# Multi-head graph attention followed by a normalised-adjacency propagation with row normalisation

A Trainium2 kernel in raw Bass, and a series of changes to it. Each change is traced through the code, then its result is given.

PE forms the sequence products in two halves of eight heads, and the vector engine moves them from PSUM into SEQ, S1 and S2. S1 is turned, stored to s1_rows in DRAM and loaded back head by head as a broadcast row in S1B. For each head and each of 16 tiles, ScalarE or the vector engine compares S1B with S2, `masked` combines the result with the adjacency mask, and PE sums the weighted values in two alternating groups of four PSUM banks. Later stages apply the output weights, the normalised adjacency and the normalisations, and a flag can choose a general softmax path. Every engine runs its own instruction list, ordered against the others by named semaphores; the vector engine and GpSimd also order themselves by an `own` counter.

## The inputs

The reference program's inputs, by name, type and shape:

~~~text
x: float32 [2048, 512]
adj: float32 [2048, 2048]
L0_gnn_W_seq: float32 [512, 512]
L0_gnn_a1: float32 [32]
L0_gnn_a2: float32 [32]
L0_gnn_W_out: float32 [512, 512]
L0_gnn_b_out: float32 [512]
~~~

## The kernel

This version passes the check below. Parts that the changes do not touch are left out, as marked.

~~~python
import numpy as np
import concourse.bass as bass
from concourse import mybir
from contextlib import ExitStack
def gat_then_normalised_adjacency(nc, x, adj, w_seq, a1, a2, w_out, b_out, x_t, adj_t, adj_p, adj_tp, out, s1_rows, seq_copy):
    f32, bf16, f16 = mybir.dt.float32, mybir.dt.bfloat16, mybir.dt.float16
    i8, i32, f8 = mybir.dt.int8, mybir.dt.int32, mybir.dt.float8e4
    ALU, ACT, AX = mybir.AluOpType, mybir.ActivationFunctionType, mybir.AxisListType
    P = 128
    N, D = x.shape
    NT = N // P
    H = 16
    DH = D // H
    DV = DH + 1
    KC = D // P
    SLOPE = 0.2
    MASKED = -65500.0
    EPS = 1e-5
    TINY = 1e-30
    TOP = 2.0 ** 15
    XS = 2.0 ** 11
    ZS = 2.0 ** 4
    SPREAD = 11.0
    CLAMP = 20.0
    NG = 16
    NQ = 4
    NE = 4
    NS = 4
    NC = 4
    NP = 6
    LAG = 5
    NZ = 4
    OWN = (1, 4, 6, 9, 12, 14)
    IB = 4
    NB = NT // IB
    HH = H // 2
    DD = D // 2
    SEQ_BANK = (0, 1, 4, 5)
    NH2 = 2 * HH
    LATE = 4
    PE_S1, PE_TR, PE_TOP = 20, 21, 22
    S1_AT, EXP_AT, HIGH_AT = 9, 10, 12
    EARLY_Z = {13: 2, 14: 3}
    EARLY = (0, 1, 2)
    TOPS_AT = {3: (0, 0, 4), 7: (0, 4, 4), 11: (0, 8, 4), 15: (0, 12, 4), 20: (1, 0, 4), 23: (1, 4, 4), 28: (1, 8, 4), 30: (1, 12, 3)}
    ROW_HEAD, LONE_HEAD = 2, 5
    LONE_AT = 500
    OWNS = ((0, 1, 4, 6, 9, 12, 14),) + (OWN,) * (H - 1)
    ACTS = [[j for j in range(NT) if j not in o] for o in OWNS]
    ZBASE = [sum(len(a) for a in ACTS[:h]) for h in range(H + 1)]
    DBASE = [sum(len(o) for o in OWNS[:h]) for h in range(H + 1)]
    ZTILES = [h * NT + j for h in range(H) for j in ACTS[h]]
    NA = 4
    GT = 4
    AT_PREP, AT_EVAC, AT_HIGH, AT_LOW, AT_HID = 4, 7, 8, 11, 13
    AT_LOWS = 9
    assert (4 * (IB - 1) + 3) * (DV + 1) <= 512 and 2 * NB == 8
    ctx = ExitStack()
    with ctx:
        def sb(name, shape, dt):
            return ctx.enter_context(nc.sbuf_tensor(name, shape, dt))
        def sem(name):
            return ctx.enter_context(nc.semaphore(name))
        MT = sb("MT", [P, NT, N], i8)
        MT8 = MT[:, :, :].bitcast(f8)
        MT32 = MT[:, :, :].bitcast(i32)
        SEQ = sb("SEQ", [P, NT, H, DV], f32)
        X1 = SEQ[:, :, :, :].rearrange("p t h d -> p t (h d)")
        RG = sb("RG", [P, 8192], f32)
# ... lines 70 to 72 left out
        XH = RG[:, :].bitcast(f16).rearrange("p (l t d) -> p l t d", l=2, t=NT)
        RZ = sb("RZ", [P, 8192], f32)
        ZH = RZ[:, :].bitcast(f16).rearrange("p (l t d) -> p l t d", l=2, t=NT)
        Z = RZ[:, 0:2048].bitcast(i8).rearrange("p (s n) -> p s n", s=NZ)
        Z32 = RZ[:, 0:2048].bitcast(i32).rearrange("p (s n) -> p s n", s=NZ)
        ZD = RZ[:, 2048:3072].bitcast(i8).rearrange("p (s n) -> p s n", s=2)
        ZD32 = RZ[:, 2048:3072].bitcast(i32).rearrange("p (s n) -> p s n", s=2)
        S1B = [RZ[:, 6144:8192], RZ[:, 4096:6144]]
        WS = [RZ[:, 6144:6144 + KC * (DD + NH2)].rearrange("p (k d) -> p k d", k=KC),
              RZ[:, 4096:4096 + KC * (DD + 2 * NH2)].rearrange("p (k d) -> p k d", k=KC)]
        WO = RZ[:, 6144:8192].rearrange("p (k d) -> p k d", k=KC)
# ... lines 84 to 86 left out
        PNW = NT * 6 * (DV + 1) // 2
        RP = sb("RP", [P, 3 * NT * P], f32)
        def operands(h):
            w = DV + 1 if h == ROW_HEAD else DV
            o = (h % 2) * PNW
            return RP[:, o:o + NT * 3 * w].bitcast(f16).rearrange("p (t c d) -> p t c d", t=NT, c=6)
        o = 2 * PNW
        TN = RP[:, o:o + 2 * NT * DV].rearrange("p (t c d) -> p t c d", t=NT, c=2)
        TB = TN.rearrange("p (b i) c d -> p b i (c d)", i=IB)
        ND = TN[:, :, 1, :]
        o += 2 * NT * DV
        V2 = RP[:, o:o + NT * 2 * DV].rearrange("p (t e d) -> p t e d", t=NT, e=2)
        RQ = sb("RQ", [P, NQ * NT * P // 2], f32)
        VMT = RP[:, o + NT * 2 * DV:o + NT * 2 * DV + NT * H].rearrange("p (t h) -> p t h", t=NT)
        XT = [m.rearrange("p (k i) -> p k i", k=KC)
              for m in (RZ[:, 0:2048], RZ[:, 2048:4096], RQ[:, 0:2048], RQ[:, 2048:4096])]
        WPR = RP[:, 2048:4096].rearrange("p (a k h d) -> p a k h d", a=2, k=KC, h=HH)
        S2P = RP[:, :].bitcast(bf16).rearrange("p (u t i) -> p u t i", u=NP, t=NT)
        S2Q = RQ[:, :].bitcast(bf16).rearrange("p (u t i) -> p u t i", u=NQ, t=NT)
        def panel(t):
            if t < NQ:
                return S2Q[:, t]
            if t < NQ + NP:
                return S2P[:, t - NQ]
            return S2Q[:, t - NQ - NP] if t < 2 * NQ + NP else S2P[:, t - 2 * NQ - NP]
        W5 = sb("W5", [P, 4, D], f32)
        BB = W5[:, 0, :]
# ... lines 114 to 119 left out
        AR = sb("AR", [1, 2 * DH], f32)
        mone = sb("mone", [P, 1], f32)
        ones = sb("ones", [P, P], bf16)
        TAB = sb("TAB", [P, 5, H, NT], f32)
        S1, S2, EE, FF, RHO = (TAB[:, i] for i in range(5))
        VC = sb("VC", [P, 3, H], f32)
        VM, C2, N2 = (VC[:, i, :] for i in range(3))
        RV = sb("RV", [P, H], f32)
        red = sb("red", [P, 2, 3 * HH], f32)
        TOPS = sb("TOPS", [3 * HH, 2], f32)
        TOPB = sb("TOPB", [3 * HH, 2, P], f32)
        LONE = sb("LONE", [P, NT], bf16)
        LONES = sb("LONES", [P, 1], bf16)
        WID = sb("WID", [P, 4], f32)
        FLAG = sb("FLAG", [P, 1], mybir.dt.int32)
        S2B, SCO, ADJ, WT = (RG[:, i * N:(i + 1) * N] for i in range(4))
        onesf, S2C, NEGM, RES = RP[:, 0:P], RP[:, P:P + NT], RP[:, P + NT:P + NT + 1], RP[:, 2 * P:2 * P + NT * DV].rearrange("p (t d) -> p t d", t=NT)
        CS = sb("CS", [P, NT], f32)
        ROW = sb("ROW", [P, NT], f32)
        DINV = sb("DINV", [P, NT], f32)
        DSX = sb("DSX", [P, NT], f32)
        DSZ = sb("DSZ", [P, NT], f32)
        RD = sb("RD", [P, NT], f32)
        AV = sb("AV", [P, 2, DH], f32)
# ... lines 144 to 149 left out
        PS = ctx.enter_context(nc.psum_tensor("bank", [P, 8, 512], f32))
# ... lines 151 to 251 left out
            def __init__(self, s):
                self.s, self.n, self.made = s, 0, 0
            def mark(self, ins):
                ins.then_inc(self.s, 1)
                self.n = self.n + 1
                self.made = self.made + 1
            def wait(self, eng):
                eng.wait_ge(self.s, self.n)
            def enter(self, i, start, per):
                self.base, self.start, self.per, self.made = self.n, start, per, 0
                self.n = i * per + (self.base - start * per)
            def leave(self, end):
                assert self.made == self.per
                self.n = self.base + (end - self.start) * self.per
        block = ctx.enter_context(nc.Block())
        DS = bass.ds
        def wide(h, e):
            d = DV + 1 if h == ROW_HEAD else DV
            u = h % 2
            v = PS[:, u * NB:(u + 1) * NB, 0:(IB - 1) * 4 * d]
            return v.rearrange("p b (i e c) -> p b i e c", i=IB - 1, e=2)[:, :, :, e, :]
        def narrow(h, lo, hi):
            d = DV + 1 if h == ROW_HEAD else DV
            u = h % 2
            o = (IB - 1) * 4 * d
            return PS[:, u * NB:(u + 1) * NB, o + lo * d:o + hi * d]
        def rows(m):
            return m.rearrange("p (b i) d -> p b i d", i=IB)
        def s1_row_there(engine, h):
            if h == 0:
                engine.wait_ge(s1b_first, 16 * NS)
            else:
                engine.wait_ge(s1b_in[h % 2], ((h + 1) // 2) * 16 * NS)
        @block.sync
        def _(sp):
            def load_x(g):
                sp.dma_start(XT[g], x_t[:, g * GT * P:(g + 1) * GT * P].rearrange("(k p) i -> p k i", p=P)).then_inc(x_in[g], 16)
            def load_adj(t):
                if t >= NA:
                    sp.wait_ge(adj_cast, t - NA + 1)
                sp.dma_start(adj_f[:, t % NA, :], adj_t[t * P:(t + 1) * P, :]).then_inc(adj_in[t % NA], 16)
            def load_s1(h, q):
                i = slice(q * (N // NS), (q + 1) * (N // NS))
                sp.dma_start(S1B[h % 2][:, i], s1_rows[h:h + 1, i].broadcast_to([P, N // NS])).then_inc(s1b_in[h % 2], 16)
            def store_s1(e):
                sp.wait_ge(s1T_sb, e + 1)
                sp.dma_start(s1_rows.rearrange("h (t p) -> (h t) p", p=P)[e * P:(e + 1) * P, :], s1T[:, e, :]).then_inc(s1_stored, 16)
            def store_seq(e, q):
                ts = slice(q * (NT // NC), (q + 1) * (NT // NC))
                sp.dma_start(seq_copy.rearrange("p (t h d) -> p t h d", t=NT, h=H)[:, ts, e * HH:(e + 1) * HH, :],
                             SEQ[:, ts, e * HH:(e + 1) * HH, :]).then_inc(seq_stored, 16)
            for lo, hi, landed in ((0, 1, x0_in), (1, 2, x1_in), (2, GT, x_in[0])):
                sp.dma_start(XT[0][:, :, lo * P:hi * P], x_t[:, lo * P:hi * P].rearrange("(k p) i -> p k i", p=P)).then_inc(landed, 16)
                if lo == 0:
                    sp.dma_start(WS[0][:, 2:4, 0:DD], w_seq[2 * P:4 * P, 0:DD].rearrange("(k p) d -> p k d", p=P)).then_inc(wseq_in[1], 16)
            for g in range(1, GT):
                load_x(g)
                load_adj(g - 1)
            sp.dma_start(WS[1][:, :, 0:DD], w_seq.rearrange("(k p) d -> p k d", p=P)[:, :, DD:D]).then_inc(wseq2_in, 16)
            for t in range(GT - 1, NT):
                load_adj(t)
            sp.wait_ge(s1_first, 16)
            sp.wait_ge(seq_ps, 2 * NT)
            for q in range(NS):
                load_s1(1, q)
            for q in range(NC):
                sp.wait_ge(g_ready, 3 * q + 1)
                store_seq(0, q)
            store_s1(1)
            for h in range(2, H):
                sp.wait_ge(z_ready, ZBASE[h - 1])
                for q in range(NS):
                    sp.wait_ge(g_ready, (h - 1) * NT + 3 * q)
                    if h == HH:
                        sp.wait_ge(s1_stored, 16)
                    load_s1(h, q)
                    if h == 3:
                        store_seq(1, q)
            sp.wait_ge(z_ready, ZBASE[H - 1])
            sp.wait_ge(g_ready, (H - 1) * NT)
            for k in range(KC):
                sp.wait_ge(g_ready, (H - 1) * NT + 3 * k)
                sp.dma_start(WO[:, k, :], w_out[k * P:(k + 1) * P, :]).then_inc(wout_in, 16)
            sp.dma_start(BB, b_out.rearrange("(o d) -> o d", o=1).broadcast_to([P, D])).then_inc(bb_in, 16)
            def load_xr(t, u):
                sp.dma_start(xr[:, u, :], x[DS(t * P, P), :]).then_inc(xr_in[u], 16)
            def general_loads():
                sp.wait_ge(hid_done, H)
                sp.wait_ge(g_used, H * NT + NG)
                sp.dma_start(SEQ[:, :, :, :].rearrange("p t h d -> p (t h d)"), seq_copy[:, :]).then_inc(gen_seq_in, 16)
                with sp.Fori(0, H) as h:
                    with sp.Fori(0, NT) as t:
                        sp.wait_ge(gen_scores, h * NT + t + 1)
                        sp.dma_start(ADJ, adj[DS(t * P, P), :]).then_inc(gen_adj_in, 16)
                sp.wait_ge(gen_head, H)
# ... lines 347 to 361 left out
        def _(gp):
# ... lines 363 to 368 left out
            gp.memset(ones[:, :], 1.0).then_inc(consts, 1)
            gp.memset(mhalf[:, :], -0.5).then_inc(consts, 1)
            own.wait(gp)
            for m, one in ((idf, 1.0), (idb, 1.0), (id2, 2.0)):
                gp.affine_select(out=m[:, :], in_=m[:, :], compare_op=ALU.not_equal, fill=one, base=0,
                                 pattern=[[-1, P]], channel_multiplier=1).then_inc(consts, 1)
            gp.wait_ge(wseq2_in, 16)
            gp.wait_ge(wa_ready, 1)
            for a in range(2):
                gp.tensor_tensor(WPR[:, a], WS[1][:, :, 0:DD].rearrange("p k (h d) -> p k h d", d=DH),
                                 AV[:, a, :].unsqueeze(1).unsqueeze(1).broadcast_to([P, KC, HH, DH]), ALU.mult).then_inc(wprod_done, 1)
            gp.wait_ge(s1T_sb, 1)
            gp.dma_start(s1_rows.rearrange("h (t p) -> (h t) p", p=P)[0:P, :], s1T[:, 0, :]).then_inc(s1_first, 16)
            gp.wait_ge(s1_first, 16)
            gp.wait_ge(seq_ps, NT)
            for q in range(NS):
                i = slice(q * (N // NS), (q + 1) * (N // NS))
                gp.dma_start(S1B[0][:, i], s1_rows[0:1, i].broadcast_to([P, N // NS])).then_inc(s1b_first, 16)
            def second_tables():
                hs = slice(HH, H)
                across = lambda m: m[:, hs].unsqueeze(2).broadcast_to([P, HH, NT])
                gp.wait_ge(vc_done, 2)
                own.mark(gp.tensor_tensor(EE[:, hs], S2[:, hs], across(C2), ALU.add))
                own.mark(gp.tensor_tensor(RHO[:, hs], S1[:, hs], across(C2), ALU.add))
                own.wait(gp)
                gp.tensor_scalar(RHO[:, hs], RHO[:, hs], CLAMP, -CLAMP, ALU.min, ALU.max).then_inc(texp_in, 1)
                gp.wait_ge(rv_done, 2)
                gp.wait_ge(texp_out, 2)
                for m in (EE, FF):
                    gp.tensor_tensor(m[:, hs], m[:, hs], across(RV), ALU.mult).then_inc(tables_second, 1)
            second_tables()
            def load_panel(t):
                gp.dma_start(panel(t), adj_p[t]).then_inc(panel_in[t], 16)
            def add_panel(t):
                gp.wait_ge(panel_in[t], 16)
                gp.dma_start(panel(t), adj_tp[t], accum_op=ALU.add).then_inc(panel_sum[t], 16)
            def load_pieces(t, h):
                for q in range(NS):
                    blocks = slice(q * (NT // NS), (q + 1) * (NT // NS))
                    gp.wait_ge(g_ready, h * NT + 3 * q + 1)
                    gp.dma_start(panel(t)[:, blocks, :], adj_p[t][:, blocks, :]).then_inc(panel_in[t], 16)
            def add_pieces(t, h):
                gp.wait_ge(panel_in[t], 16 * NS)
                for q in range(NS):
                    blocks = slice(q * (NT // NS), (q + 1) * (NT // NS))
                    gp.wait_ge(g_ready, h * NT + 3 * q + 1)
                    gp.dma_start(panel(t)[:, blocks, :], adj_tp[t][:, blocks, :], accum_op=ALU.add).then_inc(panel_sum[t], 16)
            def add_diagonal(t, pieces=1):
                gp.wait_ge(panel_sum[t], 16 * pieces)
                diag = panel(t)[:, t, :]
                gp.tensor_tensor(diag, diag, id2[:, :], ALU.add).then_inc(s2_done, 1)
# ... lines 420 to 429 left out
            def x_minus_1(t):
                gp.wait_ge(xr_in[t % 2], (t // 2) * 16 + 16)
                gp.tensor_tensor(xr[:, t % 2, :], xr[:, t % 2, :], mone[:, :].broadcast_to([P, D]), ALU.add).then_inc(xm_done, 1)
            def rstd_of(t, ready, done):
                u = t % 2
                gp.wait_ge(ready, t + 1)
                gp.tensor_tensor(rstd[:, u:u + 1], vps[:, u:u + 1], mhalf[:, 0:1], ALU.pow).then_inc(done, 1)
# ... lines 437 to 460 left out
        def _(pe):
            mm, tr = nc.tensor.matmul, nc.tensor.transpose
            pe.sem_inc(g_used, NG)
            def spread_a():
                pe.wait_ge(onerow_there, 1)
                pe.wait_ge(a_in, 32)
                mm(pb[7][:, 0:2 * DH], onerow[:, :], AR[:, :], start=True, stop=True).then_inc(a_ps, 1)
            def seq_product(n):
                t, e = n % NT, n // NT
                if n == 0:
                    pe.wait_ge(x0_in, 16)
                if n == 1:
                    pe.wait_ge(x1_in, 16)
                if n == 2:
                    pe.wait_ge(x_in[0], 16)
                if e == 0 and t >= GT and t % GT == 0:
                    pe.wait_ge(x_in[t // GT], 16)
                if n == LATE:
                    pe.wait_ge(wa_ready, 1)
                if n == NT:
                    pe.wait_ge(wseq2_in, 16)
                    pe.wait_ge(wa_ready, 2)
                if n >= 4:
                    pe.wait_ge(seq_sb, n - 3)
                w = DD + NH2 * ((t >= LATE) if e == 0 else 1 + (t < LATE))
                for k in range(KC):
                    if n == 0 and k % 2 == 0:
                        pe.wait_ge(wseq_in[k // 2], 16)
                    last = mm(pb[SEQ_BANK[n % 4]][:, 0:w], XT[t // GT][:, k, (t % GT) * P:(t % GT + 1) * P],
                              WS[e][:, k, 0:w], start=(k == 0), stop=(k == KC - 1))
                last.then_inc(seq_ps, 1)
            def score_rows(e, bank):
                pe.wait_ge(seq_sb, 2 * NT if e else NT + LATE)
                tr(bank[:, 0:P], S1[:, e * HH:(e + 1) * HH, :].rearrange("p h t -> p (h t)"), idf[:, :]).then_inc(s1T_ps, 1)
            def turn_tops(e, bank):
                pe.wait_ge(red_done, e + 1)
                tr(bank[0:3 * HH, 0:P], red[:, e, :], idf[:, :]).then_inc(red_ps, 1)
            def spread_tops(e, bank):
                pe.wait_ge(top_sb, e + 1)
                mm(bank[:, 0:3 * HH], TOPB[:, e, :], idf[0:3 * HH, 0:3 * HH], start=True, stop=True).then_inc(top_ps, 1)
            spread_a()
            for n in range(2 * NT):
                seq_product(n)
                if n == PE_S1:
                    pe.wait_ge(consts, 5)
                    score_rows(0, pb[2])
                if n == PE_TR:
                    turn_tops(0, pb[6])
                if n == PE_TOP:
                    spread_tops(0, pb[7])
            pe.wait_ge(seq_sb, 2 * NT - 2)
            def second_half(j):
                if j == 5:
                    pe.wait_ge(seq_sb, 2 * NT)
                    score_rows(1, pb[6])
                    turn_tops(1, pb[4])
                if j == 9:
                    spread_tops(1, pb[5])
            for h in range(H):
# ... lines 520 to 524 left out
                if h == 1:
                    pe.wait_ge(s1T_sb, 2)
                    pe.wait_ge(vc_done, 2)
                if h >= 2:
# ... lines 529 to 551 left out
                if h == LONE_HEAD:
                    pe.wait_ge(lone_done, 1)
                    mm(pb[2 * NB - 1][:, LONE_AT:LONE_AT + 1], ones[:, :], LONES[:, :], start=False, stop=True,
                       skip_group_check=True).then_inc(lone_ps, 1)
            def general_products():
                pe.wait_ge(gen_seq_in, 16)
# ... lines 558 to 577 left out
            def hid_transpose(t, ks):
                if t >= 2:
                    pe.wait_ge(hT_sb, t + 1)
                for k in ks:
                    last = tr(pb[t % 2][:, k * P:(k + 1) * P], X1[:, t, k * P:(k + 1) * P], idf[:, :])
                last.then_inc(hT_ps, 1)
            def out_product(t, ks):
                pe.wait_ge(hT_sb, t + 3 if t >= 2 else t + 1 + 2 * (ks[-1] // (KC - 1)))
                if t >= 2:
                    pe.wait_ge(v_added, t - 1)
                for k in ks:
                    last = mm(pb[2 + t % 2][:, :], hT[:, t % 2, k * P:(k + 1) * P], WO[:, k, :], start=(k == 0), stop=(k == KC - 1))
                if ks[-1] == KC - 1:
                    last.then_inc(o_ps, 1)
            def y_part(j):
                pe.wait_ge(xl_done, j + 1)
                for i in range(NE):
                    for l in range(2):
                        last = mm(pb[NQ + i][:, :], S2Q[:, i, j, :], XH[:, l, j, :],
                                  start=(j == 0 and l == 0), stop=(j == NT - 1 and l == 1))
                    if j == NT - 1:
                        last.then_inc(y_ps, 1)
# ... lines 600 to 616 left out
            def y_product(t, js):
# ... lines 618 to 625 left out
                if js[-1] == NT - 1:
                    last.then_inc(y_ps, 1)
            def o_product(t, js, cols=slice(0, D)):
                if js[0] == 0 and t < 8:
                    pe.wait_ge(yv_done, t + 9)
# ... lines 631 to 656 left out
        def _(sc):
            A = nc.scalar.activation
# ... lines 659 to 661 left out
            def cast_adj(t):
                sc.wait_ge(adj_in[t % NA], (t // NA) * 16 + 16)
                A(MT8[:, t, :], adj_f[:, t % NA, :], ACT.Copy, saturate=False, accum_out=CS[:, t:t + 1]).then_inc(adj_cast, 1)
            def move_s1(e, bank):
                sc.wait_ge(s1T_ps, e + 1)
                A(s1T[:, e, :], bank[:, 0:P], ACT.Copy).then_inc(s1T_sb, 1)
            def exponentials(e):
                hs = slice(e * HH, (e + 1) * HH)
                sc.wait_ge(texp_in, e + 1)
                A(FF[:, hs], EE[:, hs], ACT.Exp, scale=-SLOPE).then_inc(act, 1)
                A(RHO[:, hs], RHO[:, hs], ACT.Exp, scale=1.0 - SLOPE).then_inc(act, 1)
                sc.wait_ge(act, 2 * e + 2)
                A(EE[:, hs], EE[:, hs], ACT.Exp, scale=-1.0).then_inc(texp_out, 1)
            def high_operands(h):
                sc.wait_ge(v2_ready, h * 2 + 2)
                if h >= 2:
                    sc.wait_ge(g_used, NG + (h - 1) * NT)
                if h == 1:
                    sc.wait_ge(wa_ready, 2)
                A(operands(h)[:, :, 0:5:4, 0:DV], V2[:, :, :, :], ACT.Copy).then_inc(hi_ready, 1)
# ... lines 682 to 694 left out
            def step(h, j):
                u, m = h % 2, ZBASE[h] + ACTS[h].index(j)
                if j == ACTS[h][0]:
                    s1_row_there(sc, h)
                if m >= NZ:
                    sc.wait_ge(g_ready, ZTILES[m - NZ] + 1)
                A(Z[:, m % NZ, :], S1B[u], ACT.Sign, bias=S2[:, h, j:j + 1], scale=-1.0).then_inc(z_ready, 1)
            for t in range(NT):
                cast_adj(t)
# ... lines 704 to 725 left out
            low_sums(H - 1)
            def move_hT(t, lo=0, hi=KC, n=None):
                sc.wait_ge(hT_ps, t + 3 if n is None else n)
                if t >= 2:
                    sc.wait_ge(o_ps, t - 1)
                A(hT[:, t % 2, lo * P:hi * P], pb[t % 2][:, lo * P:hi * P], ACT.Copy).then_inc(hT_sb, 1)
            def elu_exp(t):
                sc.wait_ge(v_added, t + 1)
                A(ee[:, t % 2, :], vv[:, t % 2, :], ACT.Exp).then_inc(ex_done, 1)
            def high_x(t):
                sc.wait_ge(x1_done, t + 1)
                A(XH[:, 0, t, :], X1[:, t, 0:D], ACT.Copy, scale=DSX[:, t:t + 1]).then_inc(xh_done, 1)
# ... lines 738 to 765 left out
            def high_z(t):
                sc.wait_ge(y_ps, t + 1)
                A(ZH[:, 0, t, :], pb[(t + NQ) % 8][:, :], ACT.Copy, scale=DSZ[:, t:t + 1]).then_inc(zh_done, 1)
# ... lines 769 to 772 left out
        def _(ve):
            V = nc.vector
# ... lines 775 to 796 left out
            def move_seq(n):
# ... lines 798 to 801 left out
                if n >= LATE:
                    last = V.tensor_copy(TAB[:, 0:2, e * HH:(e + 1) * HH, t], bank[:, DD:DD + NH2].rearrange("p (a h) -> p a h", a=2))
                if NT <= n < NT + LATE:
                    last = V.tensor_copy(TAB[:, 0:2, 0:HH, t], bank[:, DD + NH2:DD + 2 * NH2].rearrange("p (a h) -> p a h", a=2))
                last.then_inc(seq_sb, 1)
            def value_tops(e, t, c):
                ve.wait_ge(seq_sb, e * NT + t + c)
                ts, hs = slice(t, t + c), slice(e * HH, (e + 1) * HH)
                V.tensor_reduce(VMT[:, ts, hs], SEQ[:, ts, hs, 0:DH], AX.X, ALU.max, apply_absolute_value=True).then_inc(vm_done, 1)
            def half(e, m):
                return m[:, e * HH:(e + 1) * HH]
            def tops_of_rows(e):
                ve.wait_ge(vm_done, 4 + 5 * e)
                own.mark(V.tensor_reduce(red[:, e, 0:HH], VMT.rearrange("p t h -> p h t")[:, e * HH:(e + 1) * HH, :], AX.X, ALU.max))
                ve.wait_ge(seq_sb, 2 * NT if e else NT + LATE)
                own.mark(V.tensor_reduce(red[:, e, HH:2 * HH], half(e, S2), AX.X, ALU.max))
                own.wait(ve)
                own.mark(V.tensor_scalar(half(e, S2), half(e, S2), -1.0, None, ALU.mult))
                own.wait(ve)
                V.tensor_reduce(red[:, e, 2 * HH:3 * HH], half(e, S2), AX.X, ALU.max).then_inc(red_done, 1)
            def tops(e, bank):
                ve.wait_ge(red_ps, e + 1)
                own.mark(V.tensor_reduce(TOPS[:, e:e + 1], bank[0:3 * HH, 0:P], AX.X, ALU.max))
                own.wait(ve)
                V.tensor_copy(TOPB[:, e, :], TOPS[:, e:e + 1].broadcast_to([3 * HH, P])).then_inc(top_sb, 1)
            def exponents(e, bank):
                ve.wait_ge(top_ps, e + 1)
                V.tensor_copy(VC[:, :, e * HH:(e + 1) * HH], bank[:, 0:3 * HH].rearrange("p (c h) -> p c h", c=3)).then_inc(vc_done, 1)
                ve.wait_ge(vc_done, e + 1)
                if e == 0:
                    c2b = half(e, C2).unsqueeze(2).broadcast_to([P, HH, NT])
                    own.mark(V.tensor_tensor(half(e, EE), half(e, S2), c2b, ALU.add))
# ... lines 834 to 836 left out
                if e == 0:
                    V.tensor_scalar(half(e, RHO), half(e, RHO), CLAMP, -CLAMP, ALU.min, ALU.max).then_inc(texp_in, 1)
                own.mark(V.tensor_copy(SEQ[:, :, e * HH:(e + 1) * HH, DH], half(e, VM).unsqueeze(1).broadcast_to([P, NT, HH])))
                own.mark(V.reciprocal(half(e, RV), half(e, VM)))
                own.wait(ve)
                V.tensor_scalar(half(e, RV), half(e, RV), TOP, None, ALU.mult).then_inc(rv_done, 1)
            def tables(e):
                ve.wait_ge(rv_done, e + 1)
                rvb = half(e, RV).unsqueeze(2).broadcast_to([P, HH, NT])
                ve.wait_ge(texp_out, e + 1)
                own.mark(V.tensor_tensor(half(e, EE), half(e, EE), rvb, ALU.mult))
                own.mark(V.tensor_tensor(half(e, FF), half(e, FF), rvb, ALU.mult))
                own.wait(ve)
                V.memset(RD[:, :], 1.0).then_inc(tabs_done, 1)
            def prep(h):
                own.wait(ve)
                for e, tab in enumerate((EE, FF)):
                    V.tensor_tensor(V2[:, :, e, :], SEQ[:, :, h, :], tab[:, h, :].unsqueeze(2).broadcast_to([P, NT, DV]),
                                    ALU.mult).then_inc(v2_ready, 1)
            def low_operands(h):
                pn = operands(h)
                ve.wait_ge(hi_ready, h + 1)
                if h == ROW_HEAD:
                    own.mark(V.memset(pn[:, :, :, DV], 0.0))
                    own.wait(ve)
                    own.mark(V.memset(pn[:, :, 4, DV], 1.0))
                own.mark(V.tensor_tensor(pn[:, :, 2:6:3, 0:DV], V2[:, :, :, :], pn[:, :, 0:5:4, 0:DV], ALU.subtract))
                own.wait(ve)
                V.tensor_scalar(pn[:, :, 1:4:2, 0:DV], pn[:, :, 4:6, 0:DV], -1.0, None, ALU.mult).then_inc(pn_ready, 1)
            def whole_sums(h):
                ve.wait_ge(low_sb, 2 * h + 2)
# ... lines 868 to 880 left out
            def degrees(h):
                r = ROW.rearrange("p (b i) -> p b i", i=IB)
                at = (DV + 1) + DV
                V.tensor_copy(r[:, :, 0:IB - 1], wide(h, 0)[:, :, :, at]).then_inc(row_sb, 1)
                V.tensor_copy(r[:, :, IB - 1], narrow(h, 1, 2)[:, :, DV]).then_inc(row_sb, 1)
            def lone_nodes():
                ve.wait_ge(row_sb, 2)
                own.mark(V.tensor_scalar(LONE[:, :], ROW[:, :], 0.0, None, ALU.is_equal))
                own.mark(V.tensor_tensor(DINV[:, :], ROW[:, :], CS[:, :], ALU.add))
                own.wait(ve)
                V.tensor_reduce(LONES[:, :], LONE[:, :], AX.X, ALU.max).then_inc(lone_done, 1)
                own.mark(V.tensor_scalar(ROW[:, :], DINV[:, :], 0.5, 1.0, ALU.mult, ALU.add))
                own.wait(ve)
                V.tensor_scalar(DINV[:, :], ROW[:, :], 1e-30, None, ALU.max).then_inc(deg_done, 1)
            def count_lone():
                ve.wait_ge(lone_ps, 1)
                ve.wait_ge(low_sb, 2 * LONE_HEAD + 2)
                own.mark(V.tensor_copy(WID[:, 3:4], pb[2 * NB - 1][:, LONE_AT:LONE_AT + 1]))
            def scale_sums(h):
                ve.wait_ge(banks_free, 2 * h + 2)
                own.mark(V.tensor_tensor(TN[:, :, 0, :], TN[:, :, 0, :], RHO[:, h, :].unsqueeze(2).broadcast_to([P, NT, DV]), ALU.mult))
            def add_sums(h):
                own.wait(ve)
                own.mark(V.scalar_tensor_tensor(ND, TN[:, :, 0, :], TINY, ND, ALU.add, ALU.add))
                own.wait(ve)
                own.mark(V.memset(TB[:, :, IB - 1, 0:DV], 0.0))
            def norms(h):
                own.wait(ve)
                own.mark(V.reciprocal(RD[:, :], ND[:, :, DH]))
            def hidden_head(h):
                if h % HH == 0:
                    ve.wait_ge(seq_stored, 16 * NC * (h // HH + 1))
                own.wait(ve)
                V.scalar_tensor_tensor(X1[:, :, h * DH:(h + 1) * DH], ND[:, :, 0:DH],
                                       VM[:, h:h + 1], RD[:, :].unsqueeze(2).broadcast_to([P, NT, DH]),
                                       ALU.mult, ALU.mult).then_inc(hid_done, 1)
            def own_step(h, j):
                u, m = h % 2, DBASE[h] + OWNS[h].index(j)
                if j == OWNS[h][0]:
                    s1_row_there(ve, h)
                if h == 0:
                    ve.wait_ge(seq_ps, NT + 2 * GT)
                V.tensor_scalar(ZD[:, m % 2, :], S1B[u], S2[:, h, j:j + 1], -1.0, ALU.is_gt, ALU.mult).then_inc(zd_ready, 1)
            def masked(h, j):
                s = (h * NT + j) % NG
                if h == 0:
                    ve.wait_ge(adj_cast, NT - NA + 1 + j * NA // NG)
                ve.wait_ge(g_used, h * NT + (j + 1))
                if j in ACTS[h]:
                    m = ZBASE[h] + ACTS[h].index(j)
                    ve.wait_ge(z_ready, m + 1)
                    V.tensor_tensor(G32[:, s, :], Z32[:, m % NZ, :], MT32[:, j, :], ALU.bitwise_and).then_inc(g_ready, 1)
                else:
                    m = DBASE[h] + OWNS[h].index(j)
                    ve.wait_ge(zd_ready, m + 1)
                    V.tensor_tensor(G32[:, s, :], ZD32[:, m % 2, :], MT32[:, j, :], ALU.bitwise_and).then_inc(g_ready, 1)
            def att_tile(h, j):
# ... lines 938 to 946 left out
                if h > 0 and j == AT_EVAC + 2:
                    scale_sums(h - 1)
                    add_sums(h - 1)
                if h > 0 and j == AT_EVAC + 3:
                    norms(h - 1)
                if j == AT_PREP and h < H - 1:
                    prep(h + 1)
                if j == AT_LOW and h < H - 1:
                    low_operands(h + 1)
                if h > 0 and j == AT_HID:
                    hidden_head(h - 1)
                if h == 0 and j == 3:
                    value_tops(1, NT - 1, 1)
                    tops_of_rows(1)
                if h == 0 and j == 10:
                    tops(1, pb[4])
                if h == 0 and j == 14:
                    exponents(1, pb[5])
                if h == HH - 2 and j == 0:
                    ve.wait_ge(tables_second, 2)
                if h == ROW_HEAD + 1 and j == NT - 1:
                    lone_nodes()
            def att_head(h):
                for j in range(NT):
                    if not (h == 0 and j in EARLY):
                        att_tile(h, j)
            weights_scores(0)
            for n in range(2 * NT):
# ... lines 975 to 980 left out
                    tops_of_rows(0)
                if n == 21:
                    tops(0, pb[6])
                if n == 22:
                    exponents(0, pb[7])
                if n == 24:
                    tables(0)
                    own.mark(V.memset(TB[:, :, IB - 1, 0:DV], 0.0))
                    prep(0)
                if n == 26:
                    own_step(0, 0)
                if n == 27:
                    low_operands(0)
                if n == 28:
                    masked(0, 0)
                if n == 29:
                    own_step(0, 1)
                if n == 30:
                    masked(0, 1)
            masked(0, 2)
            def choose_path():
                own.mark(V.tensor_tensor(RV[:, :], C2, N2, ALU.add))
                own.wait(ve)
                own.mark(V.tensor_reduce(WID[:, 0:1], RV[:, :], AX.X, ALU.max))
                own.wait(ve)
                own.mark(V.tensor_scalar(WID[:, 1:2], WID[:, 0:1], SPREAD, None, ALU.is_gt))
                own.wait(ve)
                own.mark(V.tensor_tensor(WID[:, 2:3], WID[:, 3:4], WID[:, 1:2], ALU.add))
                own.wait(ve)
                V.tensor_scalar(FLAG[:, :], WID[:, 2:3], 0.0, None, ALU.is_gt).then_inc(flag_ready, 1)
            for h in range(H - 1):
                att_head(h)
# ... lines 1013 to 1016 left out
            own.wait(ve)
            V.tensor_scalar(DSX[:, :], DINV[:, :], XS, None, ALU.mult).then_inc(dscale, 1)
            V.tensor_scalar(DSZ[:, :], DINV[:, :], 0.5 / XS * ZS, None, ALU.mult).then_inc(dscale, 1)
            ve.wait_ge(dscale, 2)
            att_head(H - 1)
# ... lines 1022 to 1026 left out
            def general_scores():
                ve.wait_ge(g_used, H * NT + NG)
                V.memset(onesf, 1.0).then_inc(gen_scores, 1)
                with ve.Fori(0, H) as h:
                    own_h = lambda s: s[:, DS(h, 1), :].rearrange("p o t -> p (o t)")
                    V.tensor_scalar(S2C, own_h(S2), -1.0, None, ALU.mult).then_inc(gen_rcp, 1)
                    ve.wait_ge(gen_rcp, h * 2 + 1)
                    V.tensor_tensor(WT.rearrange("p (t i) -> p t i", t=NT), idf[:, :].unsqueeze(1).broadcast_to([P, NT, P]),
                                    S2C.unsqueeze(2).broadcast_to([P, NT, P]), ALU.mult).then_inc(gen_diag, 1)
                    ve.wait_ge(gen_s2_sb, h * 4 + 4)
                    V.memset(NEGM, 0.0)
                    with ve.Fori(0, NT) as t:
                        s1 = S1[:, DS(h, 1), DS(t, 1)].rearrange("p o t -> p (o t)")
                        V.tensor_scalar(SCO, S2B, s1, None, ALU.add).then_inc(gen_sum, 1)
                        ve.wait_ge(gen_adj_in, h * (16 * NT) + t * 16 + 16)
                        V.tensor_scalar(ADJ, ADJ, 1.0, -MASKED, ALU.subtract, ALU.mult).then_inc(gen_sum, 1)
                        ve.wait_ge(gen_sum, h * (2 * NT) + t * 2 + 2)
                        V.scalar_tensor_tensor(SCO, SCO, SLOPE, SCO, ALU.mult, ALU.max).then_inc(gen_leaky, 1)
                        ve.wait_ge(gen_leaky, h * NT + t + 1)
                        V.tensor_tensor(SCO, SCO, ADJ, ALU.add).then_inc(gen_scores, 1)
                        ve.wait_ge(gen_scores, h * NT + t + 2)
                        V.tensor_reduce(NEGM, SCO, AX.X, ALU.max, negate=True).then_inc(gen_max, 1)
                        ve.wait_ge(gen_res_ps, h * NT + t + 1)
                        V.tensor_copy(RES[:, DS(t, 1), :].rearrange("p o d -> p (o d)"), pb[4][:, 0:DV]).then_inc(gen_res, 1)
# ... lines 1051 to 1053 left out
                    V.scalar_tensor_tensor(X1[:, :, DS(h * DH, DH)], RES[:, :, 0:DH],
                                           VM[:, DS(h, 1)], RD[:, :].unsqueeze(2).broadcast_to([P, NT, DH]),
                                           ALU.mult, ALU.mult).then_inc(gen_head, 1)
                ve.wait_ge(gen_head, H)
            ve.wait_ge(flag_ready, 1)
# ... lines 1059 to 1062 left out
            def add_bias(t):
                ve.wait_ge(o_ps, t + 1)
                V.tensor_tensor(vv[:, t % 2, :], pb[2 + t % 2][:, :], BB, ALU.add).then_inc(v_added, 1)
            def stats(t, src):
                own.wait(ve)
                own.mark(V.bn_stats(bst[:, t % 2, :], src))
            def deviation(t, done, parts=None):
                u = t % 2
                own.mark(V.bn_aggr(mv[:, u, :], bst[:, u, :] if parts is None else parts))
                own.wait(ve)
                V.tensor_scalar(vps[:, u:u + 1], mv[:, u, 1:2], EPS, None, ALU.add).then_inc(done, 1)
            def low_x(t):
                ve.wait_ge(xh_done, t + 1)
                V.scalar_tensor_tensor(XH[:, 1, t, :], X1[:, t, 0:D], DSX[:, t:t + 1], XH[:, 0, t, :],
                                       ALU.mult, ALU.subtract).then_inc(xl_done, 1)
            for n in range(NT + 4):
                elu, norm, t, u = 1 <= n <= NT, 2 <= n < NT + 2, n - 1, (n - 1) % 2
                if elu:
                    ve.wait_ge(v_added, t + 1)
                    ve.wait_ge(xm_done, t + 1)
                    V.scalar_tensor_tensor(rr[:, u, :], vv[:, u, :], 0.0, xr[:, u, :], ALU.max, ALU.add).then_inc(xr_used, 1)
                if n < NT:
                    add_bias(n)
# ... lines 1086 to 1093 left out
                if norm:
                    ve.wait_ge(rstd_done, t)
                    ve.wait_ge(hT_ps, t + 2)
                    V.tensor_scalar(X1[:, t - 1, 0:D], rr[:, 1 - u, :], mv[:, 1 - u, 0:1], rstd[:, 1 - u:2 - u],
                                    ALU.subtract, ALU.mult).then_inc(x1_done, 1)
                if elu:
                    own.wait(ve)
                    deviation(t, var_done)
            def low_z(t):
                ve.wait_ge(zh_done, t + 1)
                V.scalar_tensor_tensor(ZH[:, 1, t, :], pb[(t + NQ) % 8][:, :], DSZ[:, t:t + 1], ZH[:, 0, t, :],
                                       ALU.mult, ALU.subtract).then_inc(yv_done, 1)
            for t in range(NT):
                low_z(t)
            def sum_tile(t):
# ... lines 1109 to 1112 left out
                V.scalar_tensor_tensor(yw[:, u, :], pb[(t + NQ) % 8][:, :], 1.0 / ZS, X1[:, t, 0:D],
                                       ALU.mult, ALU.add).then_inc(ov_done, 1)
                ve.wait_ge(ov_done, t + 1)
                stats(t, yw[:, u, :])
                own.wait(ve)
                deviation(t, var2_done)
            def last_half(e):
# ... lines 1120 to 1123 left out
                V.scalar_tensor_tensor(yw[:, u, cols], pb[(t + NQ + e) % 8][:, cols], 1.0 / ZS, X1[:, t, cols],
                                       ALU.mult, ALU.add).then_inc(ov_done, 1)
                ve.wait_ge(ov_done, t + 1 + e)
                own.mark(V.bn_stats(bsth[:, e, :], yw[:, u, cols]))
            def normalise(t):
                u = t % 2
                ve.wait_ge(rstd2_done, t + 1)
                V.tensor_scalar(yw[:, u, :], yw[:, u, :], mv[:, u, 0:1], rstd[:, u:u + 1], ALU.subtract, ALU.mult).then_inc(out_ready, 1)
            for t in range(NT - 1):
                sum_tile(t)
# ... lines 1134 to 1140 left out
_INS = ['x', 'adj', 'L0_gnn_W_seq', 'L0_gnn_a1', 'L0_gnn_a2', 'L0_gnn_W_out', 'L0_gnn_b_out']
_OUTS = [((2048, 512), 'float32')]
def kernel(**inputs):
# ... lines 1144 to 1149 left out
    for name in _INS:
        a = _np.ascontiguousarray(inputs[name])
        arrays[f"in_{name}_dram"] = a
        args.append(nc.dram_tensor(f"in_{name}_dram", a.shape, _mybir.dt.from_np(a.dtype), kind="ExternalInput").ap())
    for name in ('x', 'adj'):
        a = _np.ascontiguousarray(_np.asarray(inputs[name]).T)
        arrays[f"in_{name}_t_dram"] = a
        args.append(nc.dram_tensor(f"in_{name}_t_dram", a.shape, _mybir.dt.from_np(a.dtype), kind="ExternalInput").ap())
    for name, a in (("p", inputs['adj']), ("tp", _np.asarray(inputs['adj']).T)):
        a = _np.ascontiguousarray(_np.asarray(a).reshape(16, 128, 16, 128).transpose(2, 1, 0, 3))
        arrays[f"in_adj_{name}_dram"] = a
        args.append(nc.dram_tensor(f"in_adj_{name}_dram", a.shape, _mybir.dt.from_np(a.dtype), kind="ExternalInput").ap())
    for i, (shape, dtype) in enumerate(_OUTS):
        dt = _mybir.dt.from_np(_np.dtype(dtype))
        args.append(nc.dram_tensor(f"out_{i}_dram", shape, dt, kind="ExternalOutput").ap())
    args.append(nc.dram_tensor("s1_rows_dram", (16, 2048), _mybir.dt.float32, kind="Internal").ap())
    args.append(nc.dram_tensor("seq_copy_dram", (128, 16 * 16 * 33), _mybir.dt.float32, kind="Internal").ap())
# ... lines 1167 to 1170 left out
~~~

## The check

Each version is built for the chip and then run in the instruction-level simulator with its race detector on. The run must end, and the outputs must be finite and agree with the reference within bounds. A version can fail by a data race (a PSUM bank conflict among them), a semaphore race, a deadlock, NaN or inf, wrong values, a read of memory that it has not written, or a refusal by the build. The simulator fills memory that was never written with NaN and refuses most reads of bytes that still belong to an earlier tile.

## Change 1, to the kernel above

~~~diff
--- before.py
+++ after.py
@@ -279,7 +279,7 @@
             return m.rearrange("p (b i) d -> p b i d", i=IB)
         def s1_row_there(engine, h):
             if h == 0:
-                engine.wait_ge(s1b_first, 16 * NS)
+                engine.wait_ge(s1b_first, 16)
             else:
                 engine.wait_ge(s1b_in[h % 2], ((h + 1) // 2) * 16 * NS)
         @block.sync
@@ -310,7 +310,9 @@
             sp.dma_start(WS[1][:, :, 0:DD], w_seq.rearrange("(k p) d -> p k d", p=P)[:, :, DD:D]).then_inc(wseq2_in, 16)
             for t in range(GT - 1, NT):
                 load_adj(t)
-            sp.wait_ge(s1_first, 16)
+            sp.wait_ge(s1T_sb, 1)
+            sp.dma_start(s1_rows.rearrange("h (t p) -> (h t) p", p=P)[NT:P, :], s1T[NT:P, 0, :]).then_inc(s1_stored, 16)
+            sp.wait_ge(s1_stored, 16)
             sp.wait_ge(seq_ps, 2 * NT)
             for q in range(NS):
                 load_s1(1, q)
@@ -323,7 +325,7 @@
                 for q in range(NS):
                     sp.wait_ge(g_ready, (h - 1) * NT + 3 * q)
                     if h == HH:
-                        sp.wait_ge(s1_stored, 16)
+                        sp.wait_ge(s1_stored, 32)
                     load_s1(h, q)
                     if h == 3:
                         store_seq(1, q)
@@ -378,16 +380,16 @@
                 gp.tensor_tensor(WPR[:, a], WS[1][:, :, 0:DD].rearrange("p k (h d) -> p k h d", d=DH),
                                  AV[:, a, :].unsqueeze(1).unsqueeze(1).broadcast_to([P, KC, HH, DH]), ALU.mult).then_inc(wprod_done, 1)
             gp.wait_ge(s1T_sb, 1)
-            gp.dma_start(s1_rows.rearrange("h (t p) -> (h t) p", p=P)[0:P, :], s1T[:, 0, :]).then_inc(s1_first, 16)
+            gp.dma_start(s1_rows.rearrange("h (t p) -> (h t) p", p=P)[0:NT, :], s1T[0:NT, 0, :]).then_inc(s1_first, 16)
             gp.wait_ge(s1_first, 16)
             gp.wait_ge(seq_ps, NT)
-            for q in range(NS):
-                i = slice(q * (N // NS), (q + 1) * (N // NS))
-                gp.dma_start(S1B[0][:, i], s1_rows[0:1, i].broadcast_to([P, N // NS])).then_inc(s1b_first, 16)
+            gp.dma_start(S1B[0], s1_rows[0:1, :].broadcast_to([P, N])).then_inc(s1b_first, 16)
             def second_tables():
                 hs = slice(HH, H)
                 across = lambda m: m[:, hs].unsqueeze(2).broadcast_to([P, HH, NT])
                 gp.wait_ge(vc_done, 2)
+                own.mark(gp.tensor_scalar(S2[:, hs], S2[:, hs], -1.0, 1.0, ALU.mult, ALU.mult))
+                own.wait(gp)
                 own.mark(gp.tensor_tensor(EE[:, hs], S2[:, hs], across(C2), ALU.add))
                 own.mark(gp.tensor_tensor(RHO[:, hs], S1[:, hs], across(C2), ALU.add))
                 own.wait(gp)
@@ -498,9 +500,10 @@
             def spread_tops(e, bank):
                 pe.wait_ge(top_sb, e + 1)
                 mm(bank[:, 0:3 * HH], TOPB[:, e, :], idf[0:3 * HH, 0:3 * HH], start=True, stop=True).then_inc(top_ps, 1)
-            spread_a()
             for n in range(2 * NT):
                 seq_product(n)
+                if n == 0:
+                    spread_a()
                 if n == PE_S1:
                     pe.wait_ge(consts, 5)
                     score_rows(0, pb[2])
@@ -815,10 +818,10 @@
                 own.mark(V.tensor_reduce(red[:, e, 0:HH], VMT.rearrange("p t h -> p h t")[:, e * HH:(e + 1) * HH, :], AX.X, ALU.max))
                 ve.wait_ge(seq_sb, 2 * NT if e else NT + LATE)
                 own.mark(V.tensor_reduce(red[:, e, HH:2 * HH], half(e, S2), AX.X, ALU.max))
-                own.wait(ve)
-                own.mark(V.tensor_scalar(half(e, S2), half(e, S2), -1.0, None, ALU.mult))
-                own.wait(ve)
-                V.tensor_reduce(red[:, e, 2 * HH:3 * HH], half(e, S2), AX.X, ALU.max).then_inc(red_done, 1)
+                V.tensor_reduce(red[:, e, 2 * HH:3 * HH], half(e, S2), AX.X, ALU.min, negate=True).then_inc(red_done, 1)
+                if e == 0:
+                    ve.wait_ge(red_done, 1)
+                    own.mark(V.tensor_scalar(half(e, S2), half(e, S2), -1.0, None, ALU.mult))
             def tops(e, bank):
                 ve.wait_ge(red_ps, e + 1)
                 own.mark(V.tensor_reduce(TOPS[:, e:e + 1], bank[0:3 * HH, 0:P], AX.X, ALU.max))
@@ -956,7 +959,7 @@
                 if h > 0 and j == AT_HID:
                     hidden_head(h - 1)
                 if h == 0 and j == 3:
-                    value_tops(1, NT - 1, 1)
+                    value_tops(1, NT - GT, GT)
                     tops_of_rows(1)
                 if h == 0 and j == 10:
                     tops(1, pb[4])
@@ -990,9 +993,9 @@
                 if n == 26:
                     own_step(0, 0)
                 if n == 27:
+                    masked(0, 0)
+                if n == 28:
                     low_operands(0)
-                if n == 28:
-                    masked(0, 0)
                 if n == 29:
                     own_step(0, 1)
                 if n == 30:
~~~

The change splits the first score-row store between the GpSimd and sync queues, loads head 0's row in one transfer, moves the second-half negation of S2 to GpSimd, and reorders several PE and vector steps. Two things are to be checked: whether every reader of second-half S2 is ordered correctly around the GpSimd negation, and whether the overlapping `value_tops` writes to VMT are ordered.

`tops_of_rows(1)` reads second-half S2 in its `ALU.max` and `ALU.min` reductions and no longer writes it. GpSimd negates it behind `gp.wait_ge(vc_done, 2)`. The second vc_done comes from `exponents(1)` at j == 14, which waits for top_ps of 2; that follows top_sb, red_ps and the red_done that the `ALU.min` reduction of j == 3 raises, and `own.wait(ve)` in `tops(1)` covers the marked `ALU.max` one. GpSimd's sum into EE follows `own.wait(gp)`. Vector reads for heads 8 to 15 follow `ve.wait_ge(tables_second, 2)` at h == 6. ScalarE's `step` for head 8 needs s1b_in[0] at 256, and the loads that complete it wait for g_ready of 112, so heads 0 to 6 are masked by then. The negation lies between its readers.

`30: (1, 12, 3)` and `value_tops(1, NT - GT, GT)` both write VMT tiles 12 to 14 on the vector engine. The second call waits for seq_sb of 32. `move_seq` gives its 32nd increment in step 31, behind the step-30 call, so the first write is complete. Four, four and one calls give vm_done of 9, exactly what `tops_of_rows(1)` awaits.

The split stores take rows 0:NT and NT:P, which do not overlap, and each queue waits for its own store before its loads: GpSimd for s1_first, sync for s1_stored at 16, and at 32 for the heads behind `store_s1(1)`.

Verdict: it passes the check.

Result: the version passed the check.

## Change 2, on top of change 1

~~~diff
--- before.py
+++ after.py
@@ -39,10 +39,10 @@
     NH2 = 2 * HH
     LATE = 4
     PE_S1, PE_TR, PE_TOP = 20, 21, 22
-    S1_AT, EXP_AT, HIGH_AT = 9, 10, 12
+    S1_AT, EXP_AT, HIGH_AT = 9, 11, 13
     EARLY_Z = {13: 2, 14: 3}
     EARLY = (0, 1, 2)
-    TOPS_AT = {3: (0, 0, 4), 7: (0, 4, 4), 11: (0, 8, 4), 15: (0, 12, 4), 20: (1, 0, 4), 23: (1, 4, 4), 28: (1, 8, 4), 30: (1, 12, 3)}
+    TOPS_AT = {3: (0, 0, 4), 7: (0, 4, 4), 11: (0, 8, 4), 15: (0, 12, 4), 20: (1, 0, 4), 23: (1, 4, 4), 27: (1, 8, 4)}
     ROW_HEAD, LONE_HEAD = 2, 5
     LONE_AT = 500
     OWNS = ((0, 1, 4, 6, 9, 12, 14),) + (OWN,) * (H - 1)
@@ -814,7 +814,7 @@
             def half(e, m):
                 return m[:, e * HH:(e + 1) * HH]
             def tops_of_rows(e):
-                ve.wait_ge(vm_done, 4 + 5 * e)
+                ve.wait_ge(vm_done, 4 * (e + 1))
                 own.mark(V.tensor_reduce(red[:, e, 0:HH], VMT.rearrange("p t h -> p h t")[:, e * HH:(e + 1) * HH, :], AX.X, ALU.max))
                 ve.wait_ge(seq_sb, 2 * NT if e else NT + LATE)
                 own.mark(V.tensor_reduce(red[:, e, HH:2 * HH], half(e, S2), AX.X, ALU.max))
~~~

The change moves EXP_AT and HIGH_AT one step later, moves one second-half `value_tops` call to step 27, drops the one at step 30, and lowers the vm_done count awaited by `tops_of_rows(1)`. Two things are to be checked: whether the remaining calls write every second-half VMT tile and bring vm_done to exactly 8, and whether the later `exponentials` and `high_operands` leave no circular wait with the vector engine.

The second-half calls are now (1, 0, 4) at step 20, (1, 4, 4) at 23, (1, 8, 4) at 27 and `value_tops(1, NT - GT, GT)` at head 0, j == 3. They write VMT tiles 0 to 3, 4 to 7, 8 to 11 and 12 to 15, each once. With the four first-half calls, vm_done ends at 8, and `4 * (e + 1)` awaits 4 and then 8. The step-27 call waits for seq_sb of 16 + 8 + 4 = 28, the same step-plus-one count as 24 at step 23. All tiles are written before the reduction.

`exponentials(0)` at cast step 11 waits for texp_in, which `exponents(0)` raises at vector step 22. `tables(0)` and `prep(0)` at step 24 wait for texp_out and give v2_ready of 2. `high_operands(0)` at cast step 13 waits for that 2, and `low_operands(0)` at vector step 28 for its hi_ready. `masked(0, 0)` at step 27 needs adj_cast of 13, casts 0 to 12, which precede cast step 13. Casts wait only for adj_in, and their loads only for older casts. Each wait points at an earlier place in the other queue, so no circle forms.

Verdict: it passes the check.

Result: the version passed the check.

## Change 3, on top of change 2

~~~diff
--- before.py
+++ after.py
@@ -325,7 +325,7 @@
                 for q in range(NS):
                     sp.wait_ge(g_ready, (h - 1) * NT + 3 * q)
                     if h == HH:
-                        sp.wait_ge(s1_stored, 32)
+                        sp.wait_ge(s1_stored, 16)
                     load_s1(h, q)
                     if h == 3:
                         store_seq(1, q)
~~~

The sync queue's wait on s1_stored before loading head HH's score row drops from 32 to 16. Two things are to be checked: whether s1_stored at 16 at that point implies that `store_s1(1)` has landed in s1_rows, and whether any other wait orders the `load_s1` calls for heads from HH on behind that store.

Two sync DMAs raise s1_stored: the store of `s1T[NT:P, 0, :]` and then `store_s1(1)`, 16 each. `sp.wait_ge(s1_stored, 16)` already stands between them, ahead of head 1's loads. A second wait for 16 at head HH is met by the first store alone and says nothing about `store_s1(1)`.

`store_s1(1)` is issued before `for h in range(2, H)`, on the same queue as every later `load_s1`. It writes 128 rows and each load fills 128 partitions, so all are split over the same 16 engines. The Trainium skill's page "DMA: Bandwidth & Descriptors" states that an engine's completion increment is a strongly ordered write, landing only after every earlier write of that engine. Head 2's four loads bring s1b_in[0] to 64 only when all 16 engines have reported for each, behind their shares of the store. ScalarE's `step` for head 2 waits for that 64 before its first z_ready. Before head HH, sync waits for z_ready of ZBASE[7] = 9 + 6 * 10 = 69, which includes all of head 2. The store has therefore landed before `load_s1` is issued for head 8 or any later head.

Verdict: it passes the check.

Result: the version passed the check.

## Change 4, on top of change 2

~~~diff
--- before.py
+++ after.py
@@ -959,7 +959,7 @@
                 if h > 0 and j == AT_HID:
                     hidden_head(h - 1)
                 if h == 0 and j == 3:
-                    value_tops(1, NT - GT, GT)
+                    value_tops(1, NT - 1, 1)
                     tops_of_rows(1)
                 if h == 0 and j == 10:
                     tops(1, pb[4])
@@ -993,9 +993,9 @@
                 if n == 26:
                     own_step(0, 0)
                 if n == 27:
+                    low_operands(0)
+                if n == 28:
                     masked(0, 0)
-                if n == 28:
-                    low_operands(0)
                 if n == 29:
                     own_step(0, 1)
                 if n == 30:
~~~

The last second-half `value_tops` call shrinks from four tiles to the final one, and `low_operands(0)` is again issued before `masked(0, 0)`. Two things are to be checked: whether every second-half VMT tile that `tops_of_rows(1)` reduces has been written under the current TOPS_AT, and whether hi_ready can be reached while `masked(0, 0)` waits behind `low_operands(0)`.

Under the TOPS_AT of the version it starts from, the second-half calls are (1, 0, 4), (1, 4, 4) and (1, 8, 4), which write VMT tiles 0 to 11 of heads 8 to 15. The entry for step 30 is gone there, and `value_tops(1, NT - GT, GT)` supplied tiles 12 to 15. `value_tops(1, NT - 1, 1)` writes tile 15 alone, so tiles 12, 13 and 14 have no writer for heads 8 to 15.

vm_done does not show the gap. Four first-half calls, three second-half calls and this one make 8, and `tops_of_rows(1)` waits for `4 * (e + 1)` = 8. Its `V.tensor_reduce` then takes the maximum over all 16 tiles of heads 8 to 15. VMT is columns 5376 to 5631 of RP, clear of the operands, TN, V2 and WPR, and an S2P panel there could not be loaded before the reduction without destroying VMT, so the three tiles hold bytes that were never written.

The swap is harmless. `low_operands(0)` at step 27 needs hi_ready of 1 from `high_operands(0)`, which waits for v2_ready of 2 from `prep(0)` at step 24 and for nothing from `masked(0, 0)`. The reduction reads unwritten memory of RP.

Verdict: it reads memory that it has not written, or goes out of bounds.

Result: the version read memory that it had not written, or went out of bounds.

~~~text
RuntimeError: Attempt to read data for sbuf tensor RP (id: 10) accessed memory that's partially uninitialized
~~~

## Change 5, to the kernel above

~~~diff
--- before.py
+++ after.py
@@ -323,7 +323,7 @@
                 for q in range(NS):
                     sp.wait_ge(g_ready, (h - 1) * NT + 3 * q)
                     if h == HH:
-                        sp.wait_ge(s1_stored, 16)
+                        sp.wait_ge(s1_stored, 32)
                     load_s1(h, q)
                     if h == 3:
                         store_seq(1, q)
~~~

The sync queue's wait on s1_stored before loading head HH's score row rises from 16 to 32. Two things are to be checked: whether the DMAs that increment s1_stored before that point bring it to 32, and whether the `load_s1` calls behind the wait can still be issued in time for the heads that wait on s1b_in.

In the printed code s1_stored is raised only inside `store_s1`, and sync calls that once, as `store_s1(1)`. GpSimd's store of the first half counts on s1_first instead. One DMA adds 16, so s1_stored stops at 16 and `sp.wait_ge(s1_stored, 32)` at h == HH, q == 0 can never be met.

`load_s1(8, q)` stands behind that wait on the same queue, so none of its four transfers is issued. s1b_in[0] has received 64 each for heads 2, 4 and 6, which is 192. `s1_row_there` asks for (9 // 2) * 16 * 4 = 256 at head 8, so ScalarE stops before its first `step` of head 8 and the vector engine stops at its first `own_step` of that head. Tile 0 of head 8 belongs to ACTS, so `masked(8, 0)` needs a z_ready that ScalarE never gives. g_ready cannot pass 128, and the PE sums of head 8 have no masked tile to use. Sync would have to move first, but its count has no remaining producer. Every queue stays parked.

Verdict: it deadlocks.

Result: the version deadlocked.

~~~text
DeadlockException: Deadlock detected!
simulate(): machine quiescent with 41 timeline(s) still parked — deadlock:
  core 0 I-12082: parked on SemWait { wait: SyncWait { sync_type: semaphore, id: 163, ant_name: Some("s1b_in0"), wait_mode: sem_ge_imm, wait_value: Some(256), wait_reg: None }, receive_overhead_ns: 4 }
  core 0 I-13344: parked on SemWait { wait: SyncWait { sync_type: semaphore, id: 163, ant_name: Some("s1b_in0"), wait_mode: sem_ge_imm, wait_value: Some(256), wait_reg: None }, receive_overhead_ns: 7 }
  core 0 I-13346: parked on DeviceAcquire { device: Engine { engine: DVE, component: WAIT_STAGE }, role: OTHER, parts: DeviceParts { mask: 65535, mode: 0 } }
[cut]
~~~
